# A change to a kernel

A Trainium2 kernel in raw Bass. Each change is traced through the code before it is run; then its result is given, and at the end why.

## The inputs

The reference program's inputs, by name, type and shape:

~~~text
x: float32 [3125, 64]
src: int32 [100000]
dst: int32 [100000]
edge_attr_2: float32 [100000, 2]
L0_gnn_W1: float32 [64, 64]
L0_gnn_a_src1: float32 [64]
L0_gnn_a_dst1: float32 [64]
L0_gnn_b1: float32 [64]
L0_gnn_W2: float32 [64, 64]
L0_gnn_a_src2: float32 [64]
L0_gnn_a_dst2: float32 [64]
L0_gnn_b2: float32 [64]
L1_gnn_W_fc: float32 [64, 64]
L1_gnn_W_attn: float32 [1, 386]
L1_gnn_W_edge: float32 [2, 2]
L1_gnn_W_e2n: float32 [64, 2]
L1_gnn_W_m1: float32 [64, 64]
L1_gnn_W_m2: float32 [64, 64]
L2_gnn_Wk: float32 [2, 64, 64]
L2_gnn_bk: float32 [2, 64]
L2_gnn_Wq: float32 [2, 64, 64]
L2_gnn_bq: float32 [2, 64]
L2_gnn_Wv: float32 [2, 64, 64]
L2_gnn_bv: float32 [2, 64]
L2_gnn_Ws: float32 [2, 64, 64]
L2_gnn_bs: float32 [2, 64]
L2_gnn_bias: float32 [2, 64]
L2_gnn_gamma: float32 [2, 64]
L2_gnn_beta: float32 [2, 64]
L3_gnn_W1: float32 [64, 128]
L3_gnn_b1: float32 [64]
L3_gnn_W2: float32 [64, 64]
L3_gnn_b2: float32 [64]
~~~

## The kernel

This version passes the check below. Parts that the changes do not touch are left out, as marked.

~~~python
import concourse.bass as bass
from concourse import mybir
from contextlib import ExitStack
f32 = mybir.dt.float32
i32 = mybir.dt.int32
u32 = mybir.dt.uint32
bf16 = mybir.dt.bfloat16
ALU = mybir.AluOpType
ACT = mybir.ActivationFunctionType
AX = mybir.AxisListType
P = 128
N, E, D = 3125, 100000, 64
TILES = -(-N // P)
# ... lines 14 to 16 left out
Q = 4
SPANS = -(-CHUNKS // Q)
U = 4
NG = -(-(SPANS + TILES - 1) // U) * U
VB = -(-NG * Q // P)
# ... lines 22 to 29 stand in the diff
BIG = 1e30
LN_EPS = 1e-5
BN_EPS = 1e-5
class At:
    def __init__(self, c, i=None):
        self.c, self.i = c, i
    def times(self, m, a=0):
        return self.c * m + a if self.i is None else self.i * (m * U) + (self.c * m + a)
    def rounds(self, m, a=0):
        return (self.c // U) * m + a if self.i is None else self.i * m + ((self.c // U) * m + a)
    @property
    def slot(self):
        return self.c % U
    def par(self, n):
        return self.c % n
def steps(e, stages):
    top = max(lag for lag, _ in stages)
    first = -(-(top + U) // U) * U
    def one(c, i=None):
        for lag, fn in stages:
            if i is not None or 0 <= c - lag < NG:
                fn(At(c - lag, i))
    for s in range(first):
        one(s)
    with e.Fori(0, (NG - first) // U) as i:
        for k in range(U):
            one(first + k, i)
    for s in range(NG, NG + top):
        one(s)
def build(nc, A, out):
    ctx = ExitStack()
    with ctx, nc.allow_non_contiguous_dma(reason="small columns and transposed weights"):
        def sb(name, shape, dt=f32):
            return ctx.enter_context(nc.sbuf_tensor(name, shape, dt))
# ... lines 64 to 66 left out
        def sem(name):
            if name not in made:
                made[name] = ctx.enter_context(nc.semaphore(name))
            return made[name]
# ... lines 71 to 82 left out
        def gate(e, who, s, val):
            if isinstance(val, int):
                if val > 0:
                    e.wait_ge(s, val)
            else:
                e.wait_ge(s, val)
                e.sem_inc(sem("passed_" + who), 1)
        def hold(e, s, val):
# ... lines 91 to 97 stand in the diff
        X1 = sb("X1", [P, TILES, D])
        TB = sb("TB", [P, TILES, 128])
# ... lines 100 to 106 stand in the diff
        XT = sb("XT", [D + 1, TILES * P])
        WAUG = [sb(f"WAUG{k}", [D + 1, w]) for k, w in enumerate([WT + 2] * 3 + [4 * D] * 2 + [2 * D])]
        WIN = sb("WIN", [D, 8, D])
        WTT = sb("WTT", [D, 6, D])
        W2T = sb("W2T", [D, D])
        AV = sb("AV", [D, 10])
# ... lines 113 to 121 left out
        CONST = sb("CONST", [P, 1])
        BN = sb("BN", [P, 4, D])
        ident = sb("ident", [P, P])
# ... lines 125 to 130 stand in the diff
        FLD = sb("FLD", [P, NF, VP])
        TVR = sb("TVR", [1, VP], i32)
        AS = sb("AS", [P, TILES])
        ATB = sb("ATB", [P, 3, TILES], bf16)
        zeros = sb("zeros", [P, P])
        RSTV = sb("RSTV", [P, VB, P])
        ENDV = sb("ENDV", [P, VB, P])
        PM = sb("PM", [P, VB, P])
        SMK = sb("SMK", [P, VB, P])
        HASR = sb("HASR", [1, VP])
        HASE = sb("HASE", [1, VP])
        CINS = sb("CINS", [P, 2, VB])
        CNT = sb("CNT", [P, 2, TILES])
        prep = ExitStack()
        def tmp(name, shape, dt=f32):
            return prep.enter_context(nc.sbuf_tensor(name, shape, dt))
        ioi = tmp("ioi", [P, P], i32)
        iop = tmp("iop", [P, 1], i32)
# ... lines 149 to 152 left out
        START = tmp("START", [P, 32])
        VT_F = tmp("VT_F", [P, 32])
        VT_I = tmp("VT_I", [P, 32], i32)
        VIO_I = tmp("VIO_I", [P, VB], i32)
        VIO = tmp("VIO", [P, VB])
        CMP = tmp("CMP", [P, VB, TILES - 1])
        TVP = tmp("TVP", [P, VB])
# ... lines 160 to 180 stand in the diff
        MSG = sb("MSG", [P, 2, Q, D])
        XS = MSG
        HT = sb("HT", [D, 2, Q * P])
        B = [pb(f"bank{k}", [P, 512]) for k in range(7)]
        BT = pb("bankT", [P, 1024], bf16)
        block = ctx.enter_context(nc.Block())
        AP_ATT = ["L0a", "L0b", "L1"]
        x_t = A["x"]
        def tiled(ap):
            return ap.rearrange("(t p) w -> p t w", p=P)
        KINDS = ["A", "A", "A", "B", "B", "C"]
        NA_BEFORE = [0, 1, 2, 3, 3, 3]
        ROUNDS = NG // U
        def grp(n, g, per=1, a=0):
# ... lines 195 to 206 stand in the diff
            def gather(g):
                gate(e, "pool", sem("idx_ready"), grp(n, g))
                for q in range(Q):
                    e.indirect_dma_start(
                        out=G[:, g.slot, q, 0:w], out_offset=None, in_=tabs[n][:, :],
                        in_offset=bass.IndirectOffsetOnAxis(ap=IDX[:, g.slot, q:q + 1], axis=0),
# ... lines 213 to 227 stand in the diff
            e.wait_ge(sem("parts_ready"), n + 1)
# ... lines 229 to 259 stand in the diff
        LASTR = XT[0:1, 0:VP]
        CARRY = XT[0:1, VP:2 * VP + 1]
        HALVES = [(0, 4), (4, VB)]
        def turn_blocks(e, src, b0, name):
            for h, (k0, k1) in enumerate(HALVES):
                for k in range(k0, k1):
                    mm = e.transpose(B[b0 + h][:, (k - k0) * P:(k - k0 + 1) * P], src(k), ident[:, :])
            mm.then_inc(sem(name), 1)
        def row_out(e, src, name):
            for h, (k0, k1) in enumerate(HALVES):
                for k in range(k0, k1):
                    mm = e.transpose(B[4 + h][0:1, (k - k0) * P:(k - k0 + 1) * P], src(k), ident[:, :])
            mm.then_inc(sem(name), 1)
        def row_in(e, src, name):
            for k in range(VB):
                mm = e.transpose(B[6][:, k:k + 1], src(k), ident[0:1, 0:1])
            mm.then_inc(sem(name), 1)
# ... lines 277 to 291 left out
        def act_segments(e, n):
            e.wait_ge(sem("scores_turned"), n + 1)
            for h, (k0, k1) in enumerate(HALVES):
                mm = e.activation(SV[:, k0:k1, :].rearrange("p k i -> p (k i)"), B[2 + h][:, 0:(k1 - k0) * P], ACT.Copy)
            mm.then_inc(sem("scores_in_rows"), 1)
# ... lines 297 to 299 left out
            for h, (k0, k1) in enumerate(HALVES):
                e.activation(FLD[:, F_M, k0 * P:k1 * P], B[h][:, 0:(k1 - k0) * P], ACT.Copy)
            e.wait_ge(sem("weights_back"), n + 1)
            for h, (k0, k1) in enumerate(HALVES):
                mm = e.activation(FLD[:, F_W, k0 * P:k1 * P], B[2 + h][:, 0:(k1 - k0) * P], ACT.Copy)
            mm.then_inc(sem("attention_ready"), 1)
# ... lines 306 to 312 stand in the diff
            e.wait_ge(sem("scores_in_rows"), n + 1)
            for k in range(VB):
                sc = e.tensor_tensor_scan(FV[:, k, :], RSTV[:, k, :], SV[:, k, :], -BIG, ALU.add, ALU.max)
            sc.then_inc(sem("prefix_done"), 1)
            e.wait_ge(sem("prefix_row"), n + 1)
            e.memset(CARRY[:, 0:1], -BIG)
            e.tensor_copy(LASTR[:, 0:4 * P], B[4][0:1, :])
            v(e.tensor_copy(LASTR[:, 4 * P:VP], B[5][0:1, 0:VP - 4 * P]))
            e.tensor_tensor_scan(CARRY[:, 1:VP + 1], HASR[:, :], LASTR, -BIG, ALU.add, ALU.max).then_inc(sem("prefix_carry"), 1)
            e.wait_ge(sem("prefix_cols"), n + 1)
            v(e.tensor_copy(CINS[:, 0, :], B[6][:, 0:VB]))
            v(e.tensor_tensor(MV, PM[:, :, :], CINS[:, 0, :].unsqueeze(2).to_broadcast([P, VB, P]), ALU.add))
            v(e.tensor_tensor(FV, MV, FV, ALU.max))
            for k in range(VB):
                sc = e.tensor_tensor_scan(MV[:, k, ::-1], ENDV[:, k, ::-1], FV[:, k, ::-1], -BIG, ALU.add, ALU.max)
            sc.then_inc(sem("suffix_done"), 1)
            e.wait_ge(sem("suffix_row"), n + 1)
            e.memset(CARRY[:, VP:VP + 1], -BIG)
            e.tensor_copy(LASTR[:, 0:4 * P], B[4][0:1, :])
            v(e.tensor_copy(LASTR[:, 4 * P:VP], B[5][0:1, 0:VP - 4 * P]))
            e.tensor_tensor_scan(XT[0:1, 2 * VP - 1:VP - 1:-1], HASE[:, ::-1], XT[0:1, VP - 1::-1], -BIG, ALU.add, ALU.max)\
                .then_inc(sem("suffix_carry"), 1)
            e.wait_ge(sem("suffix_cols"), n + 1)
            v(e.tensor_copy(CINS[:, 1, :], B[6][:, 0:VB]))
            v(e.tensor_tensor(FV, SMK[:, :, :], CINS[:, 1, :].unsqueeze(2).to_broadcast([P, VB, P]), ALU.add))
            v(e.tensor_tensor(MV, MV, FV, ALU.max))
            e.sem_inc(sem("maxima_done"), 1)
            v(e.tensor_tensor(FV, SV, MV, ALU.subtract))
            e.sem_inc(sem("exponents_done"), 1)
            e.wait_ge(sem("attention_ready"), n + 1)
# ... lines 343 to 362 stand in the diff
                mm.then_inc(sem("picked"), 1)
            return fn
# ... lines 365 to 371 stand in the diff
                steps(e, [(0, pe_spread(e, n, B[0])),
                          (1, pe_pick(e, n, D, lambda g, q: MSG[:, g.par(2), q, :], ("msg_ready", GATP[n])))])
# ... lines 374 to 386 stand in the diff
                    gate(e, "pe", sem("scanned"), grp(0, g, a=-1))
                    e.matmul(B[1][0:D, :], W2T[:, :], HT[:, g.par(2), :], start=True, stop=True).then_inc(sem("mlp_on_pe"), 1)
                def back(g):
                    gate(e, "pe", sem("scanned"), grp(0, g))
                    gate(e, "pe", sem("ends_copied"), grp(0, g, a=-1))
# ... lines 392 to 406 stand in the diff
            if kind == "A":
                steps(e, [(0, act_indices(e, n))])
            elif kind == "B":
                def gates(g):
                    gate(e, "act", sem("pre_ready"), grp(PREP[n], g))
                    gate(e, "act", sem("msg_ready"), grp(GATP[n], g, a=-2))
                    e.activation(SG[:, g.par(2), :, :], PR[:, g.par(2), :, :], ACT.Sigmoid).then_inc(sem("gate_ready"), 1)
                steps(e, [(0, act_indices(e, n)), (3, gates)])
            else:
                def hidden(g):
                    gate(e, "act", sem("pre_ready"), grp(2, g))
                    gate(e, "act", sem("hT_on_pe"), grp(0, g, a=-2))
                    e.activation(SG[:, g.par(2), :, :], PR[:, g.par(2), :, :], ACT.Relu).then_inc(sem("hidden_ready"), 1)
# ... lines 420 to 434 stand in the diff
                gate(e, "dve", sem("picked"), grp(n, g))
                hold(e, sem("sums_added"), grp(n, g, a=-1))
                e.tensor_tensor(ACC[:, bass.ds(t, 1), 0:w], ACC[:, bass.ds(t, 1), 0:w],
                                B[5 + g.par(2)][:, 0:w].unsqueeze(1), ALU.add).then_inc(sem("sums_added"), 1)
            return fn
        def one_hots(e, g, field, weight=None):
            for q in range(Q):
                vq = bass.ds(g.times(Q, q), 1)
                oh = e.tensor_scalar(OEF[:, g.par(2), q * P:(q + 1) * P], iotab[:, :], FLD[:, field, vq],
                                     None if weight is None else FLD[:, weight, vq], ALU.is_equal,
                                     *([] if weight is None else [ALU.mult]))
            oh.then_inc(sem("ohF_ready"), 1)
        def dve_pass(e, n):
            kind = KINDS[n]
            if kind == "A":
                def weigh(g):
                    gate(e, "dve", sem("picked"), grp(n, g, a=-2))
                    one_hots(e, g, F_DREL, F_W)
                def join(g):
# ... lines 454 to 460 stand in the diff
                if kind == "B":
                    gate(e, "dve", sem("gate_ready"), grp(GATP[n], g, a=-2))
                else:
                    gate(e, "dve", sem("hidden_ready"), grp(0, g, a=-2))
                hold(e, sem("spread_on_pe"), grp(PREP[n], g))
                e.tensor_tensor(PR[:, g.par(2), :, :], B[0][:, 0:Q * D].rearrange("p (q d) -> p q d", q=Q),
                                G[:, g.slot, :, 0:D], ALU.add).then_inc(sem("pre_ready"), 1)
            if kind == "B":
                def msg(g):
                    gate(e, "dve", sem("picked"), grp(n, g, a=-2))
                    one_hots(e, g, F_DREL)
# ... lines 472 to 483 stand in the diff
                        init = -BIG
# ... lines 485 to 537 stand in the diff
            x_in = sem("x_in")
            e.dma_start(DST_I, dst.rearrange("(p i) -> p i", p=125)).then_inc(sem("dst_in"), 16)
            e.wait_ge(sem("cleared"), 1)
            e.dma_start(X[:, 0:TILES - 1, :], x_t[0:(TILES - 1) * P, :].rearrange("(t p) w -> p t w", p=P)).then_inc(x_in, 16)
            e.dma_start(X[0:LASTN, TILES - 1, :], x_t[(TILES - 1) * P:N, :]).then_inc(x_in, 16)
            w_in = sem("weights_in")
            n = [0]
            def load(o, i):
                e.dma_start(o, i).then_inc(w_in, 16)
                n[0] += 16
            for c, nm in enumerate(["L0_gnn_W1", "L0_gnn_W2", "L1_gnn_W_fc", "L1_gnn_W_m1", "L1_gnn_W_m2"]):
                load(WIN[:, c, :], A[nm])
            load(WIN[:, 5:7, :].rearrange("o c d -> o (c d)"), A["L3_gnn_W1"])
            load(WIN[:, 7, :], A["L3_gnn_W2"])
            for c, nm in enumerate(["L0_gnn_a_src1", "L0_gnn_a_dst1", "L0_gnn_a_src2", "L0_gnn_a_dst2"]):
                load(AV[:, c:c + 1], A[nm].unsqueeze(1))
# ... lines 554 to 571 left out
        def act_prep(e):
            src, dst, attr = A["src"], A["dst"], A["edge_attr_2"]
# ... lines 574 to 605 left out
            e.dma_start(TVR[:, :].rearrange("o (k p) -> o k p", p=P), tv_d[:, :].unsqueeze(0)).then_inc(sem("walk_in"), 16)
        RECORD_PUTS = 20
        def pool_prep(e):
# ... lines 609 to 614 left out
            e.iota(VIO_I[:, :], [[P, VB]], base=0, channel_multiplier=1).then_inc(sem("iota_done"), 1)
            e.wait_ge(sem("record_in"), 16 * RECORD_PUTS)
            e.wait_ge(sem("walk_done"), 1)
            for k in range(VB):
                e.indirect_dma_start(out=REC_S[:, k, :], out_offset=None, in_=rec_d[:, :],
                                     in_offset=bass.IndirectOffsetOnAxis(ap=CVI[:, k:k + 1], axis=0)).then_inc(sem("records_in"), 16)
        def dve_prep(e, v):
            v(e.memset(X[:, TILES - 1, :], 0.0))
# ... lines 623 to 628 stand in the diff
                e.memset(WAUG[k][D:D + 1, WT:WT + 2], 0.0)
                e.memset(WAUG[k][D:D + 1, 0:D], 0.0)
            e.memset(WAUG[5][D:D + 1, 0:D], 0.0)
            e.memset(START[:, 0:32], 0.0).then_inc(sem("cleared"), 1)
# ... lines 633 to 636 left out
            e.tensor_copy(iotab[:, :], ioi[:, :])
            e.tensor_copy(iotaf[:, :], ioi[:, :])
            e.tensor_copy(VIO[:, :], VIO_I[:, :])
            v(e.tensor_copy(iopf[:, :], iop[:, :]))
            e.tensor_scalar(identb[:, :], iotab[:, :], iopf[:, :], None, ALU.is_equal)
            v(e.tensor_scalar(ident[:, :], iotaf[:, :], iopf[:, :], None, ALU.is_equal))
            v(e.tensor_scalar(lastones[:, :], ones[:, :], iopf[:, :], float(LASTN), ALU.mult, ALU.mult))
            v(e.tensor_scalar(lastones[:, :], lastones[:, :], float(LASTN * LASTN), None, ALU.is_lt))
            e.sem_inc(sem("constants_done"), 1)
# ... lines 646 to 650 left out
            e.sem_inc(sem("starts_counted"), 1)
# ... lines 652 to 654 left out
            v(e.tensor_scalar(VT_F[:, :], VT_F[:, :], float(SPANS - 1), None, ALU.min))
            v(e.tensor_tensor(VT_F[:, :], VT_F[:, :], iotaf[:, 0:32], ALU.add))
            v(e.tensor_scalar(VT_F[:, :], VT_F[:, :], float(Q), None, ALU.mult))
            v(e.tensor_tensor(CMP[:, :, :], VIO[:, :].unsqueeze(2).to_broadcast([P, VB, TILES - 1]),
                              VT_F[:, 1:TILES].unsqueeze(1).to_broadcast([P, VB, TILES - 1]), ALU.is_ge))
            v(e.tensor_reduce(TVP[:, :], CMP[:, :, :], AX.X, ALU.add))
            v(e.scalar_tensor_tensor(out=CVF[:, :], in0=TVP[:, :], scalar=-float(Q), in1=VIO[:, :], op0=ALU.mult, op1=ALU.add))
            v(e.tensor_scalar(CVF[:, :], CVF[:, :], float(CHUNKS), None, ALU.min))
            e.tensor_copy(TVPI[:, :], TVP[:, :])
            v(e.tensor_copy(CVI[:, :], CVF[:, :]))
            e.sem_inc(sem("walk_done"), 1)
            e.wait_ge(sem("records_in"), 16 * VB)
            f = lambda k: VF[:, k, :, :]
            rec = lambda k: REC_S[:, :, k * P:(k + 1) * P]
            tv = TVP[:, :].unsqueeze(2).to_broadcast([P, VB, P])
# ... lines 670 to 699 stand in the diff
                for b0 in range(0, VB, 4):
                    e.wait_ge(sem("fields_on_pe"), r + 1)
                    w = min(4, VB - b0) * P
                    e.tensor_copy(FLD[:, fl, b0 * P:b0 * P + w], B[r % 2][:, 0:w]).then_inc(sem("fields_copied"), 1)
                    r += 1
            for k, row in enumerate([HASR, HASE]):
                e.wait_ge(sem("flags_row"), k + 1)
                e.tensor_copy(row[:, 0:4 * P], B[4][0:1, :])
                e.tensor_copy(row[:, 4 * P:VP], B[5][0:1, 0:VP - 4 * P]).then_inc(sem("flags_copied"), 1)
# ... lines 709 to 719 left out
            e.wait_ge(sem("weights_folded"), 1)
            for l in range(3):
                e.tensor_copy(WAUG[l][0:D, WT:WT + 2], B[5][0:D, 2 * l:2 * l + 2])
# ... lines 723 to 729 stand in the diff
            e.wait_ge(sem("fields_done"), 1)
            r = 0
            for fl in FIELDS:
                for b0 in range(0, VB, 4):
                    if r >= 2:
                        e.wait_ge(sem("fields_copied"), r - 1)
                    for b in range(b0, min(b0 + 4, VB)):
                        mm = e.transpose(B[r % 2][:, (b - b0) * P:(b - b0 + 1) * P], VF[:, fl, b, :], ident[:, :])
                    mm.then_inc(sem("fields_on_pe"), 1)
# ... lines 739 to 744 left out
            for k, c in enumerate([0, 1, 2, 5, 6, 7]):
                mm = e.transpose(B[4][0:D, k * D:(k + 1) * D], WIN[:, c, :], ident[0:D, 0:D])
            mm.then_inc(sem("weights_turned"), 1)
# ... lines 748 to 754 left out
            for k, (blk, wm) in enumerate([(1, 3), (2, 4), (4, 3), (5, 4)]):
                mm = e.matmul(B[6][:, 256 + k * D:256 + (k + 1) * D], AV[:, 4 + blk:5 + blk].to_broadcast([D, P]), WIN[:, wm, :],
                              start=True, stop=True)
            mm.then_inc(sem("weights_folded"), 1)
        WIDE = [WT + 2] * 3 + [4 * D] * 2 + [2 * D]
        PER = [512 // w for w in WIDE]
# ... lines 761 to 763 left out
        XIN = [X, X1, X, X, X1, X]
        def pe_project(e, n):
            e.wait_ge(sem("x_ready"), n + 1)
            for k in range(TURNS):
                if k >= 2:
                    e.wait_ge(sem("xT_copied"), n * TURNS + k - 1)
                for t in range(4 * k, min(4 * k + 4, TILES)):
                    mm = e.transpose(B[k % 2][0:D, (t % 4) * P:(t % 4 + 1) * P], XIN[n][:, t, :], ident[:, :])
                mm.then_inc(sem("xT_on_pe"), 1)
            if n == 0:
                e.wait_ge(sem("weights_ready"), 1)
            for k in range(PROJ[n]):
                last = min((k + 1) * PER[n], TILES) - 1
                e.wait_ge(sem("xT_copied"), n * TURNS + last // 4 + 1)
                if k >= 2:
                    e.wait_ge(sem("proj_copied"), PBASE[n] + k - 1)
                for t in range(k * PER[n], last + 1):
                    o = (t - k * PER[n]) * WIDE[n]
                    mm = e.matmul(B[2 + k % 2][:, o:o + WIDE[n]], XT[:, t * P:(t + 1) * P], WAUG[n][:, :], start=True, stop=True)
                mm.then_inc(sem("proj_on_pe"), 1)
        def act_project(e, n):
            for k in range(TURNS):
                e.wait_ge(sem("xT_on_pe"), n * TURNS + k + 1)
                w = (min(4 * k + 4, TILES) - 4 * k) * P
                e.activation(XT[0:D, k * 4 * P:k * 4 * P + w], B[k % 2][0:D, 0:w], ACT.Copy).then_inc(sem("xT_copied"), 1)
        def dve_project(e, v, n):
            for k in range(PROJ[n]):
                e.wait_ge(sem("proj_on_pe"), PBASE[n] + k + 1)
                t0, t1 = k * PER[n], min((k + 1) * PER[n], TILES)
                bank = B[2 + k % 2][:, 0:(t1 - t0) * WIDE[n]].rearrange("p (t w) -> p t w", w=WIDE[n])
                if KINDS[n] == "A":
                    e.tensor_copy(TB[:, t0:t1, 0:WT], bank[:, :, 0:WT])
                    e.tensor_copy(AS[:, t0:t1], bank[:, :, WT])
                    e.tensor_copy(KF[:, t0:t1, 0:1], bank[:, :, WT + 1:WT + 2]).then_inc(sem("proj_copied"), 1)
                elif KINDS[n] == "B":
                    e.tensor_copy(TB[:, t0:t1, :], bank[:, :, 0:2 * D])
                    e.tensor_copy(KF[:, t0:t1, :], bank[:, :, 2 * D:3 * D])
                    e.tensor_copy(ROOT[:, t0:t1, :], bank[:, :, 3 * D:4 * D]).then_inc(sem("proj_copied"), 1)
                else:
                    e.tensor_copy(TB[:, t0:t1, 0:D], bank[:, :, 0:D])
                    e.tensor_copy(KF[:, t0:t1, :], bank[:, :, D:2 * D]).then_inc(sem("proj_copied"), 1)
# ... lines 805 to 823 left out
            if n == 2:
                e.tensor_scalar(FLD[:, F_XW, :], FLD[:, F_A0, :], WES[:, 0:1], None, ALU.mult).then_inc(sem("edge_term"), 1)
# ... lines 826 to 828 left out
            e.memset(CONST[:, :], 0.0).then_inc(sem("parts_ready"), 1)
# ... lines 830 to 835 left out
        def sums_pe(e, src, bank, o, masked):
            for t in range(TILES):
                lhs = lastones if masked and t == TILES - 1 else ones
                mm = e.matmul(bank[:, o:o + D], lhs[:, :], src[:, t, :], start=(t == 0), stop=(t == TILES - 1))
            mm.then_inc(sem("summed"), 1)
# ... lines 841 to 853 left out
        def moments(e, v):
            for s in range(2):
                v(e.tensor_tensor(T1[:, :, :], Z, per_node(CNT[:, s, :]), ALU.mult))
                e.sem_inc(sem("weighted_z"), 1)
                e.wait_ge(sem("summed"), s + 1)
            v(e.tensor_scalar(MU[:, :, :].rearrange("p s d -> p (s d)"), B[4][:, 0:2 * D], 1.0 / E, None, ALU.mult))
            for s in range(2):
# ... lines 861 to 864 left out
                e.sem_inc(sem("powers_z"), 1)
# ... lines 866 to 873 left out
            e.sem_inc(sem("moments_in"), 1)
# ... lines 875 to 889 left out
        def layernorm(e, v, last_n):
# ... lines 891 to 897 left out
            e.sem_inc(sem("ln_var"), 1)
# ... lines 899 to 904 left out
        def dve_finish(e, v, n):
            e.wait_ge(sem("sums_added"), (n + 1) * NG)
            nv = lambda k: NV[:, k, :]
            if n < 2:
# ... lines 909 to 919 left out
                e.sem_inc(sem("self_in"), 1)
# ... lines 921 to 945 left out
            elif n < 5:
# ... lines 947 to 949 left out
                e.sem_inc(sem("bn_in"), 1)
# ... lines 951 to 954 left out
                e.sem_inc(sem("bn_sq"), 1)
                e.wait_ge(sem("summed"), 6 + 2 * l + 2)
                v(e.tensor_scalar(BN[:, 1, :], B[5][:, 0:D], 1.0 / N, BN_EPS, ALU.mult, ALU.add))
                e.sem_inc(sem("bn_var"), 1)
# ... lines 959 to 971 left out
            e.sem_inc(sem("x_ready"), 1)
# ... lines 973 to 990 left out
            pool_prep(e)
            for n in range(6):
                pool_pass(e, n)
# ... lines 994 to 1000 stand in the diff
            e.wait_ge(sem("x_ready"), 7)
            e.dma_start(out[0:(TILES - 1) * P, :].rearrange("(t p) w -> p t w", p=P), X[:, 0:TILES - 1, :]).then_inc(sem("result_out"), 16)
            e.dma_start(out[(TILES - 1) * P:N, :], X[0:LASTN, TILES - 1, :]).then_inc(sem("result_out"), 16)
            e.wait_ge(sem("result_out"), 32)
# ... lines 1005 to 1011 stand in the diff
                if n == 2:
                    pe_moments(e)
                if KINDS[n] == "A":
                    pe_scores(e, n)
                    pe_segments(e, n)
                pe_pass(e, n)
                pe_finish(e, n)
# ... lines 1019 to 1025 stand in the diff
                    act_moments(e)
                if KINDS[n] == "A":
                    act_segments(e, n)
                act_pass(e, n)
                act_finish(e, n)
        @block.vector
# ... lines 1032 to 1039 stand in the diff
            for n in range(6):
                dve_project(e, v, n)
                if KINDS[n] == "A":
                    dve_scores(e, n)
# ... lines 1044 to 1046 left out
_INS = ["x", "src", "dst", "edge_attr_2", "L0_gnn_W1", "L0_gnn_a_src1", "L0_gnn_a_dst1", "L0_gnn_b1", "L0_gnn_W2",
# ... lines 1048 to 1066 left out
~~~

## The check

Each version is built for the chip and then run in the instruction-level simulator with its race detector on. The run must end, and the outputs must be finite and agree with the reference within bounds. A version can fail by a data race, a semaphore race, a deadlock, NaN or inf, wrong values, a read of memory that it has not written, or a refusal by the build. The simulator fills memory that was never written with NaN and refuses most reads of bytes that still belong to an earlier tile.

## Change 1, to the kernel above

~~~diff
--- before.py
+++ after.py
@@ -22,8 +22,7 @@
 VP = VB * P
 REC = 6 * P
 NF = 11
-F_SRC, F_DREL, F_EREL, F_RST, F_A0, F_A1, F_M, F_XW, F_SHI, F_DHI, F_SLO = range(NF)
-F_D, F_W, F_S = F_DHI, F_DHI, F_SLO
+F_SRC, F_DREL, F_EREL, F_A0, F_A1, F_M, F_XW, F_SHI, F_W, F_SLO, F_S = range(NF)
 WT = D + 1
 WA = WT + 3
 TW = [WT, WT, WT, 2 * D, 2 * D, D]
@@ -91,7 +90,7 @@
             if not isinstance(val, int) or val > 0:
                 e.wait_ge(s, val)
         rec_d = nc.dram_tensor("rec_d", [CHUNKS + 1, REC], i32)
-        ohT_d = nc.dram_tensor("ohT_d", [NG, P, 2 * Q * P], bf16)
+        rows_d = nc.dram_tensor("rows_d", [3, VP * P], bf16)
         tv_d = nc.dram_tensor("tv_d", [VB, P], i32)
         tabs = [nc.dram_tensor(f"tab{k}_d", [TILES * P, w], f32) for k, w in enumerate(TW)]
         X = sb("X", [P, TILES, D])
@@ -100,7 +99,7 @@
         KF = sb("KF", [P, TILES, D])
         KS = sb("KS", [P, TILES, 3, D], bf16)
         ROOT = sb("ROOT", [P, TILES, D])
-        ACC = sb("ACC", [P, TILES, WA])
+        ACC = sb("ACC", [P, TILES, WA + 1])
         T1 = sb("T1", [P, TILES, D])
         T2 = sb("T2", [P, TILES, D])
         NV = sb("NV", [P, 8, TILES])
@@ -125,6 +124,7 @@
         identb = sb("identb", [P, P], bf16)
         ones = sb("ones", [P, P])
         lastones = sb("lastones", [P, P])
+        onesb = sb("onesb", [P, 1], bf16)
         iotab = sb("iotab", [P, P], bf16)
         iotaf = sb("iotaf", [P, P])
         iopf = sb("iopf", [P, 1])
@@ -160,21 +160,22 @@
         TVPI = tmp("TVPI", [P, VB], i32)
         CVF = tmp("CVF", [P, VB])
         CVI = tmp("CVI", [P, VB], u32)
+        RB = tmp("RB", [P, 3, VB, P], bf16)
         PADR = tmp("PADR", [1, REC + 1], i32)
         REC_S = flat(FLD)[:, 0:VB * REC].bitcast(i32).rearrange("p (v r) -> p v r", r=REC)
-        VF = tmp("VF", [P, NF, VB, P])
+        VF = tmp("VF", [P, NF - 1, VB, P])
         prep.close()
         IDX = sb("IDX", [P, U, Q], u32)
-        RS4 = sb("RS4", [P, U, Q])
         G = sb("G", [P, U, Q, 128])
-        OT = sb("OT", [P, U, 2 * Q * P], bf16)
-        OHD = sb("OHD", [P, 2, Q, P], bf16)
-        OHS = sb("OHS", [P, 2, Q, P], bf16)
-        HID = sb("HID", [P, 2, Q, 32], bf16)
+        ROWB = sb("ROWB", [P, U, 2 * Q * P], bf16)
+        OT = sb("OT", [P, 2, 2 * Q * P], bf16)
+        OHC = sb("OHC", [P, 4, Q * P], bf16)
+        OHD = OHC[:, 0:2, :].rearrange("p a (q i) -> p a q i", q=Q)
+        OHS = OHC[:, 2:4, :].rearrange("p a (q i) -> p a q i", q=Q)
+        RSTB = OHC[0:D, :, :]
         HIS = sb("HIS", [P, 2, Q, TILES], bf16)
-        PRD = sb("PRD", [P, Q, 3, TILES])
+        PRD = sb("PRD", [P, Q, TILES])
         OEF = sb("OEF", [P, 2, Q * P])
-        MS = sb("MS", [D, 2, Q * P])
         SO = sb("SO", [D, 2, Q * P])
         PR = sb("PR", [P, 2, Q, D])
         SG = sb("SG", [P, 2, Q, D])
@@ -195,12 +196,11 @@
             return g.times(per, n * NG * per + per + a * per)
         def ring(n, g, per):
             return g.rounds(per, n * ROUNDS * per + per)
-        MASKP = 0
         GATP = [None, None, None, 0, 1, None]
         PREP = [None, None, None, 0, 1, 2]
         def rows_free(n, g, a):
             return {"A": ("picked", grp(n, g, a=a)), "B": ("msg_ready", grp(GATP[n] or 0, g, a=a)),
-                    "C": ("hT_on_pe", grp(0, g, a=a))}[KINDS[n]]
+                    "C": ("pre_ready", grp(2, g, a=a))}[KINDS[n]]
         def pool_pass(e, n):
             w = TW[n]
             e.wait_ge(sem("table_written"), 16 * (n + 1))
@@ -213,15 +213,26 @@
                     ).then_inc(sem(f"rows_in{g.slot}"), 16)
             steps(e, [(0, gather)])
         def sp_stream(e, n):
+            w = 2 if KINDS[n] == "A" else 1
+            def load(g):
+                gate(e, "sp", sem("ohT_ready"), grp(n, g, a=-U))
+                at = bass.ds(g.times(Q * P), Q * P)
+                e.dma_start(ROWB[:, g.slot, 0:w * Q * P].rearrange("p (r i) -> p r i", r=w),
+                            rows_d[0:w, at].unsqueeze(0).to_broadcast([P, w, Q * P])).then_inc(sem(f"row_in{g.slot}"), 16)
+                if KINDS[n] == "C":
+                    gate(e, "sp", sem("scanned"), grp(0, g, a=-U))
+                    e.dma_start(RSTB[:, g.slot, :].unsqueeze(1),
+                                rows_d[2:3, at].unsqueeze(0).to_broadcast([D, 1, Q * P])).then_inc(sem(f"reset_in{g.slot}"), 16)
+            steps(e, [(0, load)])
+        def dve_hot(e, n):
             w = 2 * Q * P if KINDS[n] == "A" else Q * P
-            def load(g):
-                if KINDS[n] == "A":
-                    gate(e, "sp", sem("scores_on_pe"), grp(n, g, a=-U))
-                else:
-                    gate(e, "sp", sem("spread_on_pe"), grp(PREP[n], g, a=-U))
-                e.dma_start(OT[:, g.slot, 0:w].unsqueeze(1),
-                            ohT_d[bass.ds(g.times(1), 1), :, 0:w].rearrange("g p f -> p g f")).then_inc(sem(f"ohT_in{g.slot}"), 16)
-            steps(e, [(0, load)])
+            used = ("scores_on_pe", n) if KINDS[n] == "A" else ("spread_on_pe", PREP[n])
+            def hot(g):
+                gate(e, "dve", sem(used[0]), grp(used[1], g, a=-2))
+                hold(e, sem(f"row_in{g.slot}"), ring(n, g, 16))
+                e.tensor_scalar(OT[:, g.par(2), 0:w], ROWB[:, g.slot, 0:w], iopf[:, :], None, ALU.is_equal)\
+                    .then_inc(sem("ohT_ready"), 1)
+            return hot
         def tile_of(e, g):
             return e.value_load(TVR[0:1, bass.ds(g.times(Q), 1)], min_val=0, max_val=TILES - 1)
         def pe_scores(e, n):
@@ -229,31 +240,32 @@
             def fn(g):
                 bank = B[g.par(2)]
                 t = tile_of(e, g)
-                gate(e, "pe", sem(f"ohT_in{g.slot}"), ring(n, g, 16))
+                gate(e, "pe", sem("ohT_ready"), grp(n, g))
                 gate(e, "pe", sem("score_read"), grp(n, g, a=-2))
                 for q in range(Q):
-                    e.matmul(bank[:, 3 * q:3 * q + 3], OT[:, g.slot, q * P:(q + 1) * P],
-                             KS[:, bass.ds(t, 1), :, 0:1].rearrange("p a k o -> p (a k o)"), start=True, stop=True)
-                    mm = e.matmul(bank[:, 16 + 3 * TILES * q:16 + 3 * TILES * (q + 1)], OT[:, g.slot, (Q + q) * P:(Q + q + 1) * P],
-                                  ATB[:, :, :].rearrange("p k t -> p (k t)"), start=True, stop=True)
+                    cand = bank[:, TILES * q:TILES * (q + 1)]
+                    for k in range(3):
+                        e.matmul(cand, OT[:, g.par(2), (Q + q) * P:(Q + q + 1) * P], ATB[:, k, :], start=(k == 0), stop=False)
+                    for k in range(3):
+                        mm = e.matmul(cand, OT[:, g.par(2), q * P:(q + 1) * P],
+                                      KS[:, bass.ds(t, 1), k, 0:1].rearrange("p a o -> p (a o)").to_broadcast([P, TILES]),
+                                      start=False, stop=(k == 2))
                 mm.then_inc(sem("scores_on_pe"), 1)
             steps(e, [(0, fn)])
         def dve_scores(e, n):
-            def fn(g):
-                bank = B[g.par(2)]
+            def own_tile(g):
                 vs = bass.ds(g.times(Q), Q)
                 e.tensor_tensor(HIS[:, 0, :, :], FLD[:, F_SHI, vs].unsqueeze(2).to_broadcast([P, Q, TILES]),
                                 iotaf[:, 0:TILES].unsqueeze(1).to_broadcast([P, Q, TILES]), ALU.is_equal).then_inc(sem("tile_hot"), 1)
                 gate(e, "dve", sem("scores_on_pe"), grp(n, g))
                 hold(e, sem("tile_hot"), grp(n, g))
-                e.tensor_tensor(PRD[:, :, :, :], bank[:, 16:16 + 3 * TILES * Q].rearrange("p (q k t) -> p q k t", q=Q, k=3),
-                                HIS[:, 0, :, :].unsqueeze(2).to_broadcast([P, Q, 3, TILES]), ALU.mult).then_inc(sem("own_tile"), 1)
-                e.tensor_reduce(FLD[:, F_D, vs], bank[:, 0:3 * Q].rearrange("p (q k) -> p q k", k=3), AX.X, ALU.add)
-                hold(e, sem("own_tile"), grp(n, g))
-                e.tensor_reduce(FLD[:, F_S, vs], PRD[:, :, :, :].rearrange("p q k t -> p q (k t)"), AX.X, ALU.add)\
-                    .then_inc(sem("score_read"), 1)
-            steps(e, [(0, fn)])
-            e.wait_ge(sem("score_read"), (n + 1) * NG)
+                e.tensor_tensor(PRD[:, :, :], B[g.par(2)][:, 0:TILES * Q].rearrange("p (q t) -> p q t", q=Q),
+                                HIS[:, 0, :, :], ALU.mult).then_inc(sem("score_read"), 1)
+                hold(e, sem("score_read"), grp(n, g))
+                e.tensor_reduce(FLD[:, F_S, vs], PRD[:, :, :], AX.X, ALU.add)
+            steps(e, [(0, dve_hot(e, n)), (1, own_tile)])
+            e.memset(CONST[:, :], 0.0).then_inc(sem("scores_made"), 1)
+            e.wait_ge(sem("scores_made"), n + 1)
         SV = ROOT[:, :, :].rearrange("p t d -> p (t d)")[:, 0:VP].rearrange("p (k i) -> p k i", k=VB)
         FV = T1[:, :, :].rearrange("p t d -> p (t d)")[:, 0:VP].rearrange("p (k i) -> p k i", k=VB)
         MV = T2[:, :, :].rearrange("p t d -> p (t d)")[:, 0:VP].rearrange("p (k i) -> p k i", k=VB)
@@ -306,7 +318,6 @@
         def dve_segments(e, v, n):
             slope = [0.2, 0.2, 0.01][n]
             s = FLD[:, F_S, :]
-            v(e.tensor_tensor(s, s, FLD[:, F_D, :], ALU.add))
             v(e.tensor_tensor(s, s, FLD[:, F_XW, :], ALU.add))
             v(e.scalar_tensor_tensor(out=s, in0=s, scalar=slope, in1=s, op0=ALU.mult, op1=ALU.max))
             e.sem_inc(sem("scores_ready"), 1)
@@ -343,20 +354,24 @@
         def pe_spread(e, n, bank):
             def fn(g):
                 t = tile_of(e, g)
-                gate(e, "pe", sem(f"ohT_in{g.slot}"), ring(n, g, 16))
+                gate(e, "pe", sem("ohT_ready"), grp(n, g))
                 gate(e, "pe", sem("pre_ready"), grp(PREP[n], g, a=-1))
                 for q in range(Q):
                     for k in range(3):
-                        mm = e.matmul(bank[:, q * D:(q + 1) * D], OT[:, g.slot, q * P:(q + 1) * P],
+                        mm = e.matmul(bank[:, q * D:(q + 1) * D], OT[:, g.par(2), q * P:(q + 1) * P],
                                       KS[:, bass.ds(t, 1), k, :].rearrange("p a w -> p (a w)"),
                                       start=(k == 0), stop=(k == 2))
                 mm.then_inc(sem("spread_on_pe"), 1)
             return fn
-        def pe_pick(e, n, w, src, ready):
+        def pe_pick(e, n, w, src, ready, counting=False):
             def fn(g):
                 gate(e, "pe", sem(ready[0]), grp(ready[1], g))
                 gate(e, "pe", sem("ohF_ready"), grp(n, g))
                 gate(e, "pe", sem("sums_added"), grp(n, g, a=-2))
+                if counting:
+                    gate(e, "pe", sem("counts_hot"), grp(0, g))
+                    for q in range(Q):
+                        e.matmul(B[5 + g.par(2)][:, w:w + 1], OHD[:, g.par(2), q, :], onesb[:, :], start=(q == 0), stop=(q == Q - 1))
                 for q in range(Q):
                     mm = e.matmul(B[5 + g.par(2)][:, 0:w], OEF[:, g.par(2), q * P:(q + 1) * P], src(g, q),
                                   start=(q == 0), stop=(q == Q - 1))
@@ -365,7 +380,15 @@
         def pe_pass(e, n):
             kind = KINDS[n]
             if kind == "A":
-                steps(e, [(0, pe_pick(e, n, WA, lambda g, q: G[:, g.slot, q, 0:WA], ("rows_whole", n)))])
+                pick = pe_pick(e, n, WA, lambda g, q: G[:, g.slot, q, 0:WA], ("rows_whole", n), counting=(n == 0))
+                def count(g):
+                    gate(e, "pe", sem("counts_hot"), grp(0, g))
+                    first, last = g.i is None and g.c == 0, g.i is None and g.c == NG - 1
+                    for q in range(Q):
+                        mm = e.matmul(B[0][:, 0:TILES], OHS[:, g.par(2), q, :], HIS[:, g.par(2), q, :],
+                                      start=(first and q == 0), stop=(last and q == Q - 1))
+                    mm.then_inc(sem("counted"), 1)
+                steps(e, [(0, pick), (1, count)] if n == 0 else [(0, pick)])
                 return
             e.wait_ge(sem("parts_ready"), n + 1)
             if kind == "B":
@@ -374,13 +397,9 @@
             else:
                 def turn(g):
                     gate(e, "pe", sem("hidden_ready"), grp(0, g))
-                    gate(e, "pe", sem("masks_ready"), grp(0, g))
-                    gate(e, "pe", sem("hT_copied"), grp(0, g, a=-1))
+                    gate(e, "pe", sem("hT_copied"), grp(0, g, a=-2))
                     for q in range(Q):
-                        e.matmul(B[2][0:D, q * P:(q + 1) * P], RS4[:, g.slot, q:q + 1].to_broadcast([P, D]),
-                                 ident[:, :], start=True, stop=True)
-                    for q in range(Q):
-                        mm = e.transpose(B[3][0:D, q * P:(q + 1) * P], SG[:, g.par(2), q, :], ident[:, :])
+                        mm = e.transpose(B[2 + g.par(2)][0:D, q * P:(q + 1) * P], SG[:, g.par(2), q, :], ident[:, :])
                     mm.then_inc(sem("hT_on_pe"), 1)
                 def mlp(g):
                     gate(e, "pe", sem("hT_copied"), grp(0, g))
@@ -392,15 +411,13 @@
                     for q in range(Q):
                         mm = e.transpose(B[4][:, q * D:(q + 1) * D], SO[:, g.par(2), q * P:(q + 1) * P], ident[0:D, 0:D])
                     mm.then_inc(sem("back_on_pe"), 1)
-                steps(e, [(2, mlp), (1, turn), (0, pe_spread(e, n, B[0])), (3, back),
-                          (4, pe_pick(e, n, D, lambda g, q: XS[:, g.par(2), q, :], ("ends_copied", 0)))])
+                steps(e, [(3, mlp), (0, pe_spread(e, n, B[0])), (2, turn), (4, back),
+                          (5, pe_pick(e, n, D, lambda g, q: XS[:, g.par(2), q, :], ("ends_copied", 0)))])
         def act_indices(e, n):
             def fn(g):
                 free, val = rows_free(n, g, -U)
                 gate(e, "act", sem(free), val)
                 e.activation(IDX[:, g.slot, :], FLD[:, F_SRC, bass.ds(g.times(Q), Q)], ACT.Copy).then_inc(sem("idx_ready"), 1)
-                if KINDS[n] == "C":
-                    e.activation(RS4[:, g.slot, :], FLD[:, F_RST, bass.ds(g.times(Q), Q)], ACT.Copy).then_inc(sem("masks_ready"), 1)
             return fn
         def act_pass(e, n):
             kind = KINDS[n]
@@ -420,15 +437,13 @@
                 def hT(g):
                     gate(e, "act", sem("hT_on_pe"), grp(0, g))
                     gate(e, "act", sem("mlp_on_pe"), grp(0, g, a=-2))
-                    gate(e, "act", sem("scanned"), grp(0, g, a=-2))
-                    e.activation(MS[:, g.par(2), :], B[2][0:D, :], ACT.Copy)
-                    e.activation(HT[:, g.par(2), :], B[3][0:D, :], ACT.Copy).then_inc(sem("hT_copied"), 1)
+                    e.activation(HT[:, g.par(2), :], B[2 + g.par(2)][0:D, :], ACT.Copy).then_inc(sem("hT_copied"), 1)
                 def ends(g):
                     gate(e, "act", sem("back_on_pe"), grp(0, g))
                     gate(e, "act", sem("picked"), grp(n, g, a=-2))
                     e.activation(XS[:, g.par(2), :, :], B[4][:, 0:Q * D].rearrange("p (a w) -> p a w", a=Q), ACT.Copy)\
                         .then_inc(sem("ends_copied"), 1)
-                steps(e, [(0, act_indices(e, n)), (3, hidden), (3, hT), (5, ends)])
+                steps(e, [(0, act_indices(e, n)), (4, hidden), (5, hT), (7, ends)])
         def dve_add(e, n, w):
             def fn(g):
                 t = tile_of(e, g)
@@ -454,7 +469,25 @@
                     gate(e, "dve", sem(f"rows_in{g.slot}"), ring(n, g, 64))
                     e.tensor_copy(G[:, g.slot, :, WT:WA],
                                   FLD[:, F_A0:F_M + 1, bass.ds(g.times(Q), Q)].rearrange("p f v -> p v f")).then_inc(sem("rows_whole"), 1)
-                steps(e, [(0, weigh), (0, join), (1, dve_add(e, n, WA))])
+                def counts(g):
+                    gate(e, "dve", sem("counted"), grp(0, g, a=-2))
+                    vs = bass.ds(g.times(Q), Q)
+                    for q in range(Q):
+                        vq = bass.ds(g.times(Q, q), 1)
+                        e.tensor_scalar(OHD[:, g.par(2), q, :], iotab[:, :], FLD[:, F_DREL, vq], None, ALU.is_equal)
+                        e.tensor_scalar(OHS[:, g.par(2), q, :], iotab[:, :], FLD[:, F_SLO, vq], None, ALU.is_equal)
+                    e.tensor_tensor(HIS[:, g.par(2), :, :], FLD[:, F_SHI, vs].unsqueeze(2).to_broadcast([P, Q, TILES]),
+                                    iotaf[:, 0:TILES].unsqueeze(1).to_broadcast([P, Q, TILES]), ALU.is_equal)\
+                        .then_inc(sem("counts_hot"), 1)
+                if n == 0:
+                    steps(e, [(0, counts), (0, weigh), (0, join), (1, dve_add(e, n, WA + 1))])
+                    e.wait_ge(sem("counted"), NG)
+                    e.tensor_copy(CNT[:, 0, :], B[0][:, 0:TILES]).then_inc(sem("degrees_done"), 1)
+                    e.wait_ge(sem("sums_added"), NG)
+                    e.tensor_copy(CNT[:, 1, :], ACC[:, :, WA]).then_inc(sem("degrees_done"), 1)
+                    e.wait_ge(sem("degrees_done"), 2)
+                else:
+                    steps(e, [(0, weigh), (0, join), (1, dve_add(e, n, WA))])
                 return
             def pre(g):
                 gate(e, "dve", sem(f"rows_in{g.slot}"), ring(n, g, 64))
@@ -472,12 +505,13 @@
                     hold(e, sem("gate_ready"), grp(GATP[n], g))
                     e.tensor_tensor(MSG[:, g.par(2), :, :], SG[:, g.par(2), :, :], G[:, g.slot, :, D:2 * D],
                                     ALU.mult).then_inc(sem("msg_ready"), 1)
-                steps(e, [(1, msg), (0, pre), (2, dve_add(e, n, D))])
+                steps(e, [(0, dve_hot(e, n)), (2, msg), (1, pre), (3, dve_add(e, n, D))])
             else:
                 def scan(g):
                     p, o = g.par(2), 1 - g.par(2)
                     gate(e, "dve", sem("picked"), grp(n, g, a=-2))
                     one_hots(e, g, F_EREL)
+                    gate(e, "dve", sem(f"reset_in{g.slot}"), ring(0, g, 16))
                     gate(e, "dve", sem("mlp_on_pe"), grp(0, g))
                     gate(e, "dve", sem("back_on_pe"), grp(0, g, a=-2))
                     if g.i is None and g.c == 0:
@@ -485,53 +519,9 @@
                     else:
                         init = SO[:, o, Q * P - 1:Q * P]
                         hold(e, sem("scanned"), grp(0, g, a=-1))
-                    e.tensor_tensor_scan(SO[:, p, :], MS[:, p, :], B[1][0:D, :], init, ALU.add, ALU.max)\
+                    e.tensor_tensor_scan(SO[:, p, :], RSTB[:, g.slot, :], B[1][0:D, :], init, ALU.add, ALU.max)\
                         .then_inc(sem("scanned"), 1)
-                steps(e, [(2, scan), (0, pre), (4, dve_add(e, n, D))])
-        def dve_index(e):
-            def build_oh(g):
-                gate(e, "dve", sem("idx_on_pe"), g.times(1, 1 - 2))
-                for q in range(Q):
-                    v = bass.ds(g.times(Q, q), 1)
-                    e.tensor_scalar(OHD[:, g.par(2), q, :], iotab[:, :], FLD[:, F_DREL, v], None, ALU.is_equal)
-                    e.tensor_scalar(OHS[:, g.par(2), q, :], iotab[:, :], FLD[:, F_SLO, v], None, ALU.is_equal)
-                    e.tensor_scalar(HIS[:, g.par(2), q, :], iotab[:, 0:TILES], FLD[:, F_SHI, v], None, ALU.is_equal)
-                    oh = e.tensor_scalar(HID[:, g.par(2), q, :], iotab[:, 0:32], FLD[:, F_DHI, v], None, ALU.is_equal)
-                oh.then_inc(sem("oh_built"), 1)
-            steps(e, [(0, build_oh)])
-            e.wait_ge(sem("idx_on_pe"), NG)
-            e.tensor_copy(CNT[:, 0, :], B[0][:, 0:TILES])
-            e.tensor_copy(CNT[:, 1, :], B[1][:, 0:TILES]).then_inc(sem("degrees_done"), 1)
-        def pe_index(e):
-            def count(g):
-                gate(e, "pe", sem("oh_built"), g.times(1, 1))
-                gate(e, "pe", sem("ohT_copied"), g.times(1, 0))
-                first, last = g.i is None and g.c == 0, g.i is None and g.c == NG - 1
-                for q in range(Q):
-                    e.transpose(BT[:, q * P:(q + 1) * P], OHD[:, g.par(2), q, :], identb[:, :])
-                    e.transpose(BT[:, (Q + q) * P:(Q + q + 1) * P], OHS[:, g.par(2), q, :], identb[:, :])
-                for q in range(Q):
-                    e.matmul(B[0][:, 0:TILES], OHS[:, g.par(2), q, :],
-                             HIS[:, g.par(2), q, :],
-                             start=(first and q == 0), stop=(last and q == Q - 1))
-                    mm = e.matmul(B[1][:, 0:32], OHD[:, g.par(2), q, :], HID[:, g.par(2), q, :],
-                                  start=(first and q == 0), stop=(last and q == Q - 1))
-                mm.then_inc(sem("idx_on_pe"), 1)
-            steps(e, [(1, count)])
-        def act_index(e):
-            def evac(g):
-                gate(e, "act", sem("idx_on_pe"), g.times(1, 1))
-                gate(e, "act", sem(f"ohT_out{g.slot}"), g.rounds(16))
-                e.activation(OT[:, g.slot, :], BT[:, :], ACT.Copy).then_inc(sem("ohT_copied"), 1)
-            steps(e, [(0, evac)])
-        def sp_index(e):
-            def store(g):
-                gate(e, "sp", sem("ohT_copied"), g.times(1, 1))
-                e.dma_start(ohT_d[bass.ds(g.times(1), 1), :, :].rearrange("g p f -> p g f"),
-                            OT[:, g.slot, :].unsqueeze(1)).then_inc(sem(f"ohT_out{g.slot}"), 16)
-            steps(e, [(0, store)])
-            for k in range(U):
-                e.wait_ge(sem(f"ohT_out{k}"), 16 * ROUNDS)
+                steps(e, [(0, dve_hot(e, n)), (4, scan), (1, pre), (6, dve_add(e, n, D))])
         FULL = CHUNKS - 1
         def sp_prep(e):
             dst = A["dst"]
@@ -623,6 +613,7 @@
             e.memset(XT[D:D + 1, :], 1.0)
             e.memset(ones[:, :], 1.0)
             e.memset(zeros[:, :], 0.0)
+            e.memset(onesb[:, :], 1.0)
             e.memset(FLD[:, F_XW, :], 0.0)
             for k in range(3):
                 e.memset(WAUG[k][:, D:WT], 0.0)
@@ -670,30 +661,33 @@
             HII = REC_S[:, :, 2 * P:3 * P]
             e.tensor_copy(f(F_SRC), rec(0))
             e.tensor_copy(f(F_DREL), rec(1))
-            e.tensor_copy(f(F_RST), rec(2))
+            e.tensor_copy(f(F_M), rec(2))
             e.tensor_copy(f(F_EREL), rec(3))
             e.tensor_copy(f(F_A0), REC_S[:, :, 4 * P:6 * P].bitcast(f32).rearrange("p v (k a) -> p v k a", a=2)[:, :, :, 0])
             v(e.tensor_copy(f(F_A1), REC_S[:, :, 4 * P:6 * P].bitcast(f32).rearrange("p v (k a) -> p v k a", a=2)[:, :, :, 1]))
-            e.tensor_tensor(f(F_RST), f(F_DREL), f(F_RST), ALU.not_equal)
+            e.tensor_tensor(f(F_M), f(F_DREL), f(F_M), ALU.not_equal)
             e.tensor_tensor(f(F_EREL), f(F_DREL), f(F_EREL), ALU.is_equal)
             v(e.tensor_scalar(HII, f(F_SRC), -(P / 2 - 0.5), 1.0 / P, ALU.add, ALU.mult))
             v(e.tensor_copy(f(F_SHI), HII))
             v(e.tensor_scalar(f(F_SLO), f(F_SHI), -float(P), None, ALU.mult))
             v(e.tensor_tensor(f(F_SLO), f(F_SLO), f(F_SRC), ALU.add))
-            v(e.tensor_scalar(f(F_DHI), tv, -float(P), None, ALU.mult))
-            v(e.tensor_tensor(f(F_DREL), f(F_DREL), f(F_DHI), ALU.add))
+            v(e.tensor_scalar(f(F_W), tv, -float(P), None, ALU.mult))
+            v(e.tensor_tensor(f(F_DREL), f(F_DREL), f(F_W), ALU.add))
             e.tensor_scalar(ENDV[:, :, :], f(F_EREL), 0.0, -BIG, ALU.is_equal, ALU.mult)
             v(e.scalar_tensor_tensor(out=f(F_EREL), in0=f(F_EREL), scalar=20000.0, in1=f(F_DREL), op0=ALU.mult, op1=ALU.add))
-            e.tensor_scalar(RSTV[:, :, :], f(F_RST), -BIG, None, ALU.mult)
-            v(e.tensor_scalar(f(F_RST), f(F_RST), -BIG, None, ALU.mult))
+            e.tensor_scalar(RSTV[:, :, :], f(F_M), -BIG, None, ALU.mult)
+            v(e.tensor_scalar(f(F_M), f(F_M), -BIG, None, ALU.mult))
             for k in range(VB):
                 e.tensor_tensor_scan(PM[:, k, :], zeros[:, :], RSTV[:, k, :], 0.0, ALU.add, ALU.min)
                 v(e.tensor_tensor_scan(SMK[:, k, ::-1], zeros[:, :], ENDV[:, k, ::-1], 0.0, ALU.add, ALU.min))
             v(e.tensor_scalar(f(F_XW), f(F_DREL), 0.0, None, ALU.is_lt))
-            v(e.tensor_scalar(f(F_DHI), f(F_DREL), float(P), None, ALU.is_ge))
-            v(e.tensor_tensor(f(F_XW), f(F_XW), f(F_DHI), ALU.add))
+            v(e.tensor_scalar(f(F_W), f(F_DREL), float(P), None, ALU.is_ge))
+            v(e.tensor_tensor(f(F_XW), f(F_XW), f(F_W), ALU.add))
             v(e.scalar_tensor_tensor(out=f(F_SHI), in0=f(F_XW), scalar=1000.0, in1=f(F_SHI), op0=ALU.mult, op1=ALU.add))
-            v(e.scalar_tensor_tensor(out=f(F_DHI), in0=f(F_XW), scalar=1000.0, in1=tv, op0=ALU.mult, op1=ALU.add))
+            e.tensor_copy(RB[:, 0, :, :], f(F_DREL))
+            e.tensor_copy(RB[:, 1, :, :], f(F_SLO))
+            v(e.tensor_copy(RB[:, 2, :, :], f(F_M)))
+            e.sem_inc(sem("rows_built"), 1)
             e.sem_inc(sem("fields_done"), 1)
             r = 0
             for fl in FIELDS:
@@ -723,7 +717,7 @@
             e.tensor_copy(WES[:, :], B[6][:, 0:2 + 2 * D])
             v(e.tensor_copy(UV[:, :, :].rearrange("p c d -> p (c d)"), B[6][:, 256:512]))
             e.sem_inc(sem("weights_ready"), 1)
-        FIELDS = [F_SRC, F_DREL, F_EREL, F_RST, F_A0, F_A1, F_SHI, F_DHI, F_SLO]
+        FIELDS = [F_SRC, F_DREL, F_EREL, F_A0, F_A1, F_SHI, F_SLO]
         def pe_prep(e):
             e.wait_ge(sem("starts_counted"), 1)
             e.matmul(B[0][:, 0:32], ones[0:125, :], START[0:125, :], start=True, stop=True).then_inc(sem("starts_summed"), 1)
@@ -994,7 +988,10 @@
         @block.sync
         def _(e):
             sp_prep(e)
-            sp_index(e)
+            e.wait_ge(sem("rows_built"), 1)
+            for f in range(3):
+                e.dma_start(rows_d[f:f + 1, :].rearrange("o (k v i) -> v (o k) i", k=VB, v=P), RB[:, f, :, :]).then_inc(sem("rows_stored"), 16)
+            e.wait_ge(sem("rows_stored"), 48)
             for n in range(6):
                 sp_table(e, n)
                 sp_stream(e, n)
@@ -1005,7 +1002,6 @@
         @block.tensor
         def _(e):
             pe_prep(e)
-            pe_index(e)
             e.wait_ge(sem("walk_in"), 16)
             for n in range(6):
                 pe_project(e, n)
@@ -1019,7 +1015,6 @@
         @block.scalar
         def _(e):
             act_prep(e)
-            act_index(e)
             for n in range(6):
                 act_project(e, n)
                 if n == 2:
@@ -1032,8 +1027,6 @@
         def _(e):
             v = Own(e, "dve_done")
             dve_prep(e, v)
-            dve_index(e)
-            e.wait_ge(sem("degrees_done"), 1)
             e.wait_ge(sem("x_in"), 32)
             e.wait_ge(sem("walk_in"), 16)
             e.sem_inc(sem("x_ready"), 1)
~~~

### Trace

**1. Hunks in order.**
- Field indices are renumbered: F_RST, F_DHI and F_D go, and F_W=8 and F_S=10 get their own rows.
- `ohT_d` becomes `rows_d` [3, VP*P].
- ACC is one column wider. `onesb` and `RB` are added, and VF has NF-1 fields.
- ROWB is added. OT is two deep. OHC backs OHD, OHS and RSTB. RS4, HID and MS go, and PRD shrinks.
- For kind C, `rows_free` now uses `pre_ready`.
- SP broadcasts rows, and `dve_hot` builds the one-hots.
- Scores sum six matmuls into TILES columns.
- `pe_pick` gains a count column, `count` moves into pass 0, and the index pass is removed.
- Pass C gets new lags, with `turn` in B[2+par].
- Prep builds RB, and SP stores it to `rows_d`.

**2. Field indices.** NG is 220 if the hidden CHUNKS is 782, giving VB=7 and VP=896. REC_S covers FLD fields 0..5. F_XW is 6, so its early zeroing lies outside REC_S. VF uses indices up to F_SLO=9 and has 10 fields. `F_A0:F_M+1` is 3..5, three columns, matching WT:WA. F_M and F_W of FLD are filled by ACT before `attention_ready`, ahead of `weigh` and `join`. F_SLO comes in through FIELDS and no longer shares F_S, so `counts` in pass 0 reads it intact after scoring. The FIELDS list drives both PE and DVE: 14 rounds on each side.

**3. Row layout.** RB[v, f, k, i] is stored with `"o (k v i) -> v (o k) i"`, so chunk k*128+v, edge i lands at chunk*128+i. `bass.ds(g.times(Q * P), Q * P)` reads four chunks of 128: 0..511 for g=0, 512..1023 for g=1. FLD puts the same chunk in column k*128+v, so they agree. Bf16 holds 0..127 exactly. An out-of-tile DREL rounds to a value still below 0 or at least 128, so it matches no partition. -1e30 rounds slightly, which is harmless for a reset.

**4. Is RB overwritten before SP has read it?** RB is in `prep`, whose space is reused by ROWB, OT, G and the rest. `e.wait_ge(sem("rows_stored"), 48)` needs all three stores, and loads follow it. DVE's first new write there, OT, holds on `row_in0`. G follows `table_written`, issued by SP later. IDX follows `scores_turned`, downstream of the scores. VF is read by PE until `fields_copied`, which precedes `x_ready` and hence projection. The wait inside `sp_table` is not printed, but its data is projection output. The order holds.

**5. Row slots and semaphores.** `load(g)` waits on `ohT_ready` for g-4, and `hot(g-4)` held on `row_in`, so each slot has one DMA in flight per semaphore. At n=1, g=0 the value is 220+1-4=217, which is hot(216), slot 0. `hot(g)` waits for PE's g-2 use of OT[par]. At n=5, g=0 that is 2*220-1, spread(218) of pass 4, parity 0. At n=3 the value is not positive, but DVE's pass 2 `own_tile` had already waited for every score. This closes.

**6. Score matmuls.** Each `cand` is 25 fp32 columns, four making 100. k=0 of the source parts has start=True, and the other five accumulate. A later q's start clears bits for the bank, but earlier groups are finished and their data stays, as the Trainium skill's PSUM page states. Both operands are bf16. The KS part broadcasts a [P,1] slice with step 0 over 25 columns, so every t carries the destination score, and the HIS mask keeps one. For an out-of-tile edge SHI is shifted by 1000, giving 0 as before. `score_read` now rides the only PSUM read, so PE may reuse the bank at g+2.

**7. Does F_S finish before its reader?** The final reduce has no increment. It is followed by `e.memset(CONST[:, :], 0.0).then_inc(sem("scores_made"), 1)` and a wait for n+1. The Trainium skill's VectorE page says the next op starts after the pipe drains, while visibility needs a semaphore or an intervening op; both are here. PRD's rewrite by the next multiply also follows the reduce: the hold on `tile_hot`, raised by a DVE instruction after that reduce, covers it.

**8. Counting in pass 0.** PE step c issues pick(c), then count(c-1). `counts(g)` waits for counted(g-2), and count(g-2) comes after pick(g-1), so OHD[par] is free as well. At g=2 this needs pick(1), which needs only DVE step 1. At g=3, pick(2) needs sums(0), added in DVE step 1. So there is no cycle. B[0] accumulates with start only at g=0 and stop at g=219, and nothing else in pass A writes it. ACT's last read of B[0] precedes `attention_ready`, hence `counts_hot`. The count column is written first at column 68; the second group's start clears bits, not data. dve_add then takes 69 columns.

**9. ACC column 68.** Is it zeroed? The clearing of ACC is in lines left out. Whether it names the whole tensor or 0:WA cannot be read, so nothing is concluded.

**10. Pass B order.** DVE step c runs hot(c), msg(c-2), pre(c-1), add(c-3). msg(c-2) needs gates(c-2), at ACT step c+1 behind idx(c+1), which needs msg(c-3). pre(c-1) needs spread(c-1), behind pick(c-3), which needs msg(c-3). All lie earlier.

**11. Pass C order.** DVE step c needs PE steps up to c-1 and ACT up to c+1. PE step c needs DVE c and ACT c+2: hT(c-3), hidden(c-2), ends(c-5). ACT c+2 needs turn(c-3) and back(c-5) from PE c-1, and pre(c-2) from DVE c-1. That is acyclic. SP may block on scanned(g-5) before row(g); scan(g-5) is in DVE step g-1, before hot(g). RSTB slot g is reloaded after scanned(g-4). B[2+par] waits for hT_copied(g-2). PR, SG, HT and SO keep their two-step gates. G in C is read only by `pre`, so `pre_ready` frees it.

**12. RSTB over OHC.** PE's reads of OHD and OHS end with counted=NG, awaited by DVE in pass 0, and SP's pass 5 follows DVE work. The scan takes bf16 SBUF and fp32 PSUM on partitions 0..63, with an fp32 output.

**13. Space.** The later tensors fall from about 45,248 to 43,872 bytes. Prep loses 3,584 for VF and gains 5,376 for RB; ACC gains 100. Growth is under 2 KiB, and the total cannot be formed because declarations are left out.

**14. Removed waits.** `masks_ready`, `ohT_in`, `ohT_copied` and `idx_on_pe` lose both sides among the printed lines. `degrees_done` now gets two increments and a wait for 2.

**15. Weighing.** No printed line yields a fault. The riskiest new access is G reusing the bytes of RB, closed by `e.wait_ge(sem("rows_stored"), 48)` and the later `table_written`. What remains open is the unseen ACC clearing and the space total. The forecast is a pass.

Verdict before the run: it passes the check (chance of passing: 77 in 100).

### Result

The version read memory that it had not written, or went out of bounds.

~~~text
RuntimeError: Attempt to read data for sbuf tensor FLD (id: 46) accessed memory that's partially uninitialized
~~~

## Trying a fix

The message names FLD and a partly unwritten read. If CHUNKS is 782, as the trace likely assumes, NG is 220, VB is 7 and VP is 896. `own_tile` writes `FLD[:, F_S, vs]` for NG * Q = 880 columns. In `dve_segments`, `s = FLD[:, F_S, :]` is then read over all 896, so columns 880 to 895 are NaN. Before the change `F_S` was `F_SLO`, and the FIELDS copies filled the full width. The renumbered line giving `F_S` its own row 10 removed that fill. A repair can supply a finite tail before pass 0. Clearing the row beside `F_XW` does so once and keeps every full-width view. Row 10 lies outside REC_S, which covers rows 0 to 5. `F_W` and `F_M` are written full width before their printed reads, so they need nothing.

~~~diff
--- before.py
+++ after.py
@@ -616,4 +616,5 @@
             e.memset(onesb[:, :], 1.0)
             e.memset(FLD[:, F_XW, :], 0.0)
+            e.memset(FLD[:, F_S, :], 0.0)
             for k in range(3):
                 e.memset(WAUG[k][:, D:WT], 0.0)
~~~

The clear precedes scoring by many waited DVE operations, and scoring overwrites the first 880 columns. The tail stays finite through the later passes and belongs to padding chunks, whose masked scores are likely zero too. No space or semaphore count changes. The run stopped early in pass 0, so later faults may be hidden: the unseen clearing of ACC column 68, or an ordering in the new passes. These leave moderate doubt, but a pass is forecast. Chance of passing: 80 in 100.

The patched version passed the check.

The pass confirms that the unwritten tail of row `F_S` was the fault that stopped the run; the patched version was not run on a chip. It cures that fault with one extra clear in prep and keeps the whole change. That the tail belongs to padding chunks rests partly on left-out lines. Pass 0 as the place of the stop is read from the code, since the message names only FLD.

## Why change 1 failed

The rule comes from the message and the stated check: every byte that a DVE operand such as `s` reads must have been written. Before the change, the shared row met it through FIELDS, and scoring overwrote only part of it. On a chip, the tail would hold stale bytes; `one_hots` never reads weights there, but the scan that signals `suffix_carry` starts from the tail, and whether its flags stop the leak rests on left-out lines.

The trace in hindsight. Step 2 had the sizes, "NG is 220" and "VB=7 and VP=896", and said that F_SLO "no longer shares F_S", but of those two rows it checked only that F_SLO stays intact. It never asked who now fills the whole of F_S's own row. Step 7 asked "Does F_S finish before its reader?", which is about order, and assumed coverage. Multiplying NG by Q, or looking for F_S in the new FIELDS list, would have shown the gap. Step 15's "No printed line yields a fault" is therefore false. The places left open, ACC's clearing and the space total, were not this failure, and the patched version passed with both as they were.

To carry over. When a change splits two names that shared one buffer row, check that the new row's writers cover every column its readers take; here the old alias had filled the padding past NG*Q.
